# A change to a kernel

A Trainium2 kernel in Tile. Each change is traced through the code before it is run; then its result is given, and at the end why.

## The inputs

From the reference program:

~~~python
kernel_name = 'mk_gnn_preln_d1_gnn_r8_e6f850'
def setup_inputs(seed: int=0):
    np.random.seed(seed)
    _w = jnp.asarray
    def _rec_inputs():
        import jax
        import jax.numpy as jnp
        _gk = jax.random.key(seed)
        x = -0.000202 + 1 * jax.random.normal(jax.random.fold_in(_gk, 1), (12500, 128), jnp.float32)
        _s = jax.random.randint(jax.random.fold_in(_gk, 2), (200000,), 0, 12500, jnp.int32)
        _d = jax.random.randint(jax.random.fold_in(_gk, 3), (200000,), 0, 12500, jnp.int32)
        _loop = jnp.arange(12500, dtype=jnp.int32)
        src = jnp.concatenate([_s, _d, _loop])
        dst = jnp.concatenate([_d, _s, _loop])
        _o = jnp.argsort(dst, stable=True)
        src = src[_o]
        dst = dst[_o]
        edge_attr_20 = -8.62073e-06 + 0.999901 * jax.random.normal(jax.random.fold_in(_gk, 12), (412500, 20), jnp.float32)
        edge_weight = jax.random.uniform(jax.random.fold_in(_gk, 13), (412500,), jnp.float32, 0.0, 0.999999)
        return (x, src, dst, edge_attr_20, edge_weight)
    x, src, dst, edge_attr_20, edge_weight = _rec_inputs()
    def _L0_gnn_setup():
        import jax, jax.numpy as jnp
        import numpy as np
        N_ATOMS = 6250
        N_EDGES = 200000
        N_ATOM_BASIS = 128
        N_RBF = 20
        N_FILTERS = 128
        LOG2 = 0.6931471805599453
        def ssp(x):
            return jax.nn.softplus(x) - LOG2
        key = jax.random.key(seed)
        ks = jax.random.split(key, 16)
        x = jax.random.normal(ks[0], (N_ATOMS, N_ATOM_BASIS), dtype=jnp.float32)
        f_ij = jax.random.normal(ks[1], (N_EDGES, N_RBF), dtype=jnp.float32)
        rcut_ij = jax.random.uniform(ks[2], (N_EDGES,), dtype=jnp.float32)
        idx_i = jnp.sort(jax.random.randint(ks[3], (N_EDGES,), 0, N_ATOMS))
        idx_j = jax.random.randint(ks[4], (N_EDGES,), 0, N_ATOMS)
        s = lambda fi: 1.0 / np.sqrt(fi)
        W_in2f = jax.random.normal(ks[5], (N_ATOM_BASIS, N_FILTERS), dtype=jnp.float32) * s(N_ATOM_BASIS)
        W_f1 = jax.random.normal(ks[6], (N_RBF, N_FILTERS), dtype=jnp.float32) * s(N_RBF)
        b_f1 = jnp.zeros((N_FILTERS,), dtype=jnp.float32)
        W_f2 = jax.random.normal(ks[7], (N_FILTERS, N_FILTERS), dtype=jnp.float32) * s(N_FILTERS)
        b_f2 = jnp.zeros((N_FILTERS,), dtype=jnp.float32)
        W_o1 = jax.random.normal(ks[8], (N_FILTERS, N_ATOM_BASIS), dtype=jnp.float32) * s(N_FILTERS)
        b_o1 = jnp.zeros((N_ATOM_BASIS,), dtype=jnp.float32)
        W_o2 = jax.random.normal(ks[9], (N_ATOM_BASIS, N_ATOM_BASIS), dtype=jnp.float32) * s(N_ATOM_BASIS)
        b_o2 = jnp.zeros((N_ATOM_BASIS,), dtype=jnp.float32)
        return {'x': x, 'f_ij': f_ij, 'rcut_ij': rcut_ij, 'idx_i': idx_i, 'idx_j': idx_j, 'W_in2f': W_in2f, 'W_f1': W_f1, 'b_f1': b_f1, 'W_f2': W_f2, 'b_f2': b_f2, 'W_o1': W_o1, 'b_o1': b_o1, 'W_o2': W_o2, 'b_o2': b_o2}
    _L0_gnn_all = _L0_gnn_setup()
    _L0_gnn_in = {k: v for k, v in _L0_gnn_all.items() if k in ('W_in2f', 'W_f1', 'b_f1', 'W_f2', 'b_f2', 'W_o1', 'b_o1', 'W_o2', 'b_o2')}
    del _L0_gnn_all
    return {'x': x, 'src': src, 'dst': dst, 'edge_attr_20': edge_attr_20, 'edge_weight': edge_weight, 'L0_gnn_W_in2f': _L0_gnn_in['W_in2f'], 'L0_gnn_W_f1': _L0_gnn_in['W_f1'], 'L0_gnn_b_f1': _L0_gnn_in['b_f1'], 'L0_gnn_W_f2': _L0_gnn_in['W_f2'], 'L0_gnn_b_f2': _L0_gnn_in['b_f2'], 'L0_gnn_W_o1': _L0_gnn_in['W_o1'], 'L0_gnn_b_o1': _L0_gnn_in['b_o1'], 'L0_gnn_W_o2': _L0_gnn_in['W_o2'], 'L0_gnn_b_o2': _L0_gnn_in['b_o2']}
~~~

## The kernel

This version passes the check below. Parts that the changes do not touch are left out, as marked.

~~~python
from contextlib import ExitStack
import concourse.bass as bass
import concourse.tile as tile
from concourse import mybir
from concourse.ap import dram_disjoint_views
from concourse.masks import make_identity
from concourse._compat import with_exitstack
F32 = mybir.dt.float32
BF16 = mybir.dt.bfloat16
F16 = mybir.dt.float16
I32 = mybir.dt.int32
AF = mybir.ActivationFunctionType
ALU = mybir.AluOpType
PSUM = bass.MemoryType.PSUM
P = 128
TG = 16
CH = 512
NCHUNK = TG * P // CH
QT = CH // P
SEGS = (105, 36, 30, 19, 8, 4)
XK = 300
RW = P + 1
VIEWS = 16
BG = 8
ZR = 8
ZN = 1
WR = 42
PK = 2
HOLD = 16
WARM = 12
BACK = 8
SBP = 2
SBD = 2
UT = 9
BIG = float(1 << 11)
EPS = 1e-5
FIRST = 64
NEAR = 2 * P
SORT = (tuple(29 + i * 23 // 20 * 4 for i in range(43)) + tuple(range(225, 397, 4))
        + tuple(range(401, 505, 4)))
NS = len(SORT)
GR = 9
GJ = 3
EX = 16
SB3 = 3
MB = 8
EARLY = BACK
LATE = 66
FROM = 430
SW = 107
SF = 44
PRE = 8
def ceil_div(a, b):
    return -(-a // b)
# ... lines 55 to 79 left out
):
    nc = tc.nc
    N, D = x.shape
    NG = f_t.shape[0]
    RBF = w_f1.shape[0]
    FR = RBF * NCHUNK
    NT = NG * TG
    assert D == P and src_t.shape == (P, NT)
    NTILE = ceil_div(N, P)
    SUMT = ceil_div(N + P, P)
    parts = next(n for n in range(3, SUMT + 1) if SUMT % n == 0)
    const = ctx.enter_context(tc.tile_pool(name="const", bufs=1))
    NBLK = NTILE
    NFLAG = 6 * len(SEGS) + 9
    QB = QT * NBLK
    assert sum(SEGS) == NG
    NCH = ceil_div(n_edges, CH)
    LAST = ceil_div(n_edges - (NCH - 1) * CH, P)
    class Segment:
        def __init__(self, k):
            self.g0 = sum(SEGS[:k])
            self.c0 = self.g0 * NCHUNK
            self.c1 = min((self.g0 + SEGS[k]) * NCHUNK, NCH)
            own = [c * CH * N // n_edges for c in (self.c0, self.c1)]
            self.b0 = max(0, own[0] - P // 2) // (P * BG) * BG
# ... lines 105 to 109 left out
            def low(m):
                return max(0, int(m - 5 * m ** 0.5)) // ZR * ZR
            self.low = low(mean)
            self.low_last = low(mean * (N % P or P) / P)
            self.rows = self.row(NBLK)
            self.table = tc.dram_tile([self.rows, RW], F32, name=f"slots{k}")
# ... lines 116 to 118 left out
        def tiles(self, b):
            return self.T + (self.b0 <= b < self.b1)
        def row(self, b):
            return (b * self.T + min(max(b - self.b0, 0), self.b1 - self.b0)) * P
    def sbuf(name, shape, dtype=F32):
        return const.tile(shape, dtype, name=name)
    def spread(t, n):
        return t[:, None, :].to_broadcast([t.shape[0], n, P])
    QN = QT * P
    NQ = ceil_div(N, QN)
    NC = NG * NCHUNK
    NPART = ceil_div(NC, P)
    WP = 3 * WR
# ... lines 132 to 147 left out
    before = sbuf("before", [P, P])
# ... lines 149 to 154 left out
    after = sbuf("after", [P, P], F16)
# ... lines 156 to 179 left out
    ln = ctx.enter_context(tc.tile_pool(name="ln", bufs=2))
    state = ctx.enter_context(tc.tile_pool(name="state", bufs=1))
    early_room = state.tile([P, NTILE * P], F32, name="early_room", tag="agg")
# ... lines 183 to 192 left out
    NP = NC // PK
    heads = [slice(0, FIRST // PK), slice(FIRST // PK, NP)]
    shifts = [sbuf(f"shift{i}", [1, h.stop - h.start], I32) for i, h in enumerate(heads)]
    def early_row(k):
        return early_room[0:1, rows_at + k * NC:rows_at + k * NC + NP]
    first = early_row(0).bitcast(I32)
    base, last_w, strays, kept_in = (early_row(k) for k in range(1, 5))
    def load_x(q, lo=0, hi=QT):
        if q == 0:
            xb = ln.tile([P, QT, P], F32, name="xb")
# ... lines 203 to 205 left out
        n = min(QT, NTILE - q * QT)
        full = min(n, N // P - q * QT)
        xb = ln.tile([P, QT, P], F32, name="xb")
        if full < n:
            nc.vector.memset(xb[:, full:n, :], 0.0)
            nc.sync.dma_start(xb[:N % P, full, :], x[q * QN + full * P:N, :])
        if full:
            nc.sync.dma_start(xb[:, :full, :], x[q * QN:q * QN + full * P, :]
                              .rearrange("(c p) f -> p c f", p=P))
        return xb
    def first_load(i):
        h = heads[i]
        nc.sync.dma_start(first[:, h], dst_c[h.start * PK:h.stop * PK:PK, 0:1]
                          .rearrange("c o -> o c"))
    def runs(i):
        h = heads[i]
        c0 = h.start
        while c0 < h.stop:
            t = table_of[c0 * PK]
            c1 = next((c for c in range(c0, h.stop) if table_of[c * PK] != t), h.stop)
            yield c0, c1, t
            c0 = c1
    def bounds(i, engine):
        for c0, c1, t in runs(i):
            engine.memset(base[:, c0:c1], float(tables[t][0]))
            engine.memset(last_w[:, c0:c1], float(tables[t][1] - WR))
            yield
# ... lines 233 to 249 left out
    def part_load(k):
        c0, n = parts_c[k]
        nc.sync.dma_start(dc[k][:n, :], dst_c[c0:c0 + n, :])
        nc.sync.dma_start(d0_i[k][:n, :], dst_c[c0:c0 + n:PK, 0:1][:, None, :]
                          .to_broadcast([n // PK, PK, 1]))
    def relative(k, engine=nc.vector):
        n = parts_c[k][1]
        d0 = ln.tile([P, 1], F32, name="d0")
        engine.tensor_copy(d0[:n, :], d0_i[k][:n, :])
        if k == 0:
            engine.memset(d0[:SBP, :], 0.0)
        engine.tensor_scalar(rel[:n, k, :], dc[k][:n, :], d0[:n, :], None, op0=ALU.subtract)
    def rel_store(k):
        c0, n = parts_c[k]
        nc.sync.dma_start(rel_d[c0:c0 + n, :], rel[:n, k, :])
    def ranges(psum):
        ends = ln.tile([P, 2, NPART], F32, name="ends", bufs=1)
# ... lines 267 to 278 left out
        worst = ln.tile([P, 1], F32, name="worst_rel", bufs=1)
# ... lines 280 to 283 left out
    def direct(c, n=1):
        nc.sync.dma_start(dst_b[:, c * CH:(c + n) * CH],
                          dst_c[c:c + n, :].rearrange("c e -> (c e)")[None, :]
                          .to_broadcast([P, n * CH]))
# ... lines 288 to 326 left out
        nc.vector.scalar_tensor_tensor(after, ident, BIG, after, op0=ALU.mult, op1=ALU.add)
        nc.vector.tensor_scalar(rest_of, after, -1.0, 1.0, op0=ALU.mult, op1=ALU.add)
    def biases(psum):
        nc.vector.tensor_scalar(nbf1, bf1, -1.0, None, op0=ALU.mult)
        b12 = psum[:, 0, :]
        nc.tensor.matmul(b12, bf1.to_broadcast([P, P]), wf2, start=True, stop=True)
        nc.vector.tensor_add(bf12, b12, bf2)
    def late_loads():
        nc.sync.dma_start(wo1, w_o1)
        nc.sync.dma_start(wo2, w_o2)
        nc.sync.dma_start(bo1, b_o1[:, None])
        nc.sync.dma_start(bo2, b_o2[None, :].to_broadcast([P, P]))
    def late_biases(psum):
        nc.vector.tensor_scalar(nbo1, bo1, -1.0, None, op0=ALU.mult)
        b12 = psum[:, 0, :]
        nc.tensor.matmul(b12, bo1.to_broadcast([P, P]), wo2, start=True, stop=True)
        nc.vector.tensor_add(bo2, b12, bo2)
# ... lines 344 to 346 left out
    def make_h(q, psum, lo=0, hi=QT, hb=None, apart=False):
# ... lines 348 to 354 left out
        st = ln.tile([P, QT, 6], F32, name="st")
        mv = ln.tile([P, QT, 2], F32, name="mv")
# ... lines 357 to 361 left out
        rs = ln.tile([P, QT], F32, name="rs")
# ... lines 363 to 365 left out
        ve = ln.tile([P, QT], F32, name="ve")
        nc.vector.tensor_scalar(ve[:, ts], mv[:, ts, 1], EPS, -0.5, op0=ALU.add, op1=ALU.mult)
        r2 = ln.tile([P, QT], F32, name="r2")
# ... lines 369 to 381 left out
        xT = ln.tile([P, QT, P], F32, name="xT")
# ... lines 383 to 389 left out
        if hb is None:
            hb = ln.tile([P, QT, 3, P], BF16, name="hb")
# ... lines 392 to 417 left out
    def softplus_parts(a, r, z, bias):
        nc.scalar.activation(a, z, AF.Abs, bias=bias)
        nc.scalar.activation(r, z, AF.Relu, bias=bias)
    def softplus_end(a, r):
        softplus_logs(a)
        nc.vector.tensor_add(r, r, a)
    def softplus_logs(a):
        nc.scalar.activation(a, a, AF.Exp, scale=-1.0)
        nc.scalar.activation(a, a, AF.Ln, bias=half, scale=0.5)
    def x_pieces(t0, n):
        n0 = t0 * P
        full = min(n, N // P - t0)
        rest = N - n0 - full * P if full < n else 0
        pieces = []
        if full:
            pieces.append((P, slice(0, full), slice(n0, n0 + full * P)))
        if rest:
            pieces.append((rest, slice(full, n), slice(n0 + full * P, N)))
        return pieces
    def x_load(xo, pieces):
        for p, cs, rows in pieces:
            nc.sync.dma_start(xo[:p, cs, :], x[rows, :].rearrange("(c p) f -> p c f", p=p))
    def x_bias(xo, pieces, engine=nc.vector, b=bo2):
        for p, cs, rows in pieces:
            xi = xo[:p, cs, :]
            engine.tensor_add(xi, xi, spread(b[:p, :], xi.shape[1]))
    def finish(t0, n, sT, quad, psum, z, xo=None, v=None):
        pieces = x_pieces(t0, n)
        if xo is None:
            xo = quad.tile([P, QT, P], F32, name="xo", bufs=6)
# ... lines 448 to 451 left out
        a_n = quad.tile([P, CH], F32, name="a_out", tag="a", bufs=3)[:, :n * P]
        r_n = quad.tile([P, CH], F32, name="r_out", tag="r", bufs=3)[:, :n * P]
# ... lines 454 to 458 left out
        if v is None:
            v = psum.tile([P, QT, P], F32, name="v_out", tag="v", bufs=3)
# ... lines 461 to 470 left out
    def anyway(edge, quad, psum):
        none = edge.tile([P, SUMT // parts * P], F32, name="none", bufs=1)
# ... lines 473 to 476 left out
        with tc.For_i(0, NG, 1) as g:
            f = edge.tile([P, CH], F32, name="f")
# ... lines 479 to 482 left out
            for name, t in (("src", src_t), ("dst", dst_t)):
                e = edge.tile([P, TG], I32, name=name)
                nc.sync.dma_start(e, t[:, bass.ds(g * TG, TG)])
                ends.append(e)
            rcut = edge.tile([P, TG], F32, name="rcut")
            nc.sync.dma_start(rcut, rcut_t[:, bass.ds(g * TG, TG)])
            src = edge.tile([P, TG], F32, name="src_f")
            nc.vector.tensor_copy(src, ends[0])
            a = edge.tile([P, NCHUNK, CH], F32, name="a")
            r = edge.tile([P, NCHUNK, CH], F32, name="r")
            for c in range(NCHUNK):
                z = psum.tile([P, 2, CH], F32, name="z")[:, 0, :]
# ... lines 495 to 498 left out
            count = edge.tile([P, TG], F32, name="count")
            other = edge.tile([P, TG], F32, name="other")
            row = edge.tile([P, TG], I32, name="row")
            for t in range(TG):
                c, i = divmod(t, QT)
                nodes = psum.tile([P, P], F32, name="nodes")
                nc.tensor.transpose(nodes, src[:, t:t + 1].to_broadcast([P, P]), ident)
                same = quad.tile([P, P], F32, name="same")
                nc.vector.tensor_scalar(same, nodes, src[:, t:t + 1], rcut[:, t:t + 1],
                                        op0=ALU.is_equal, op1=ALU.mult)
                mark = quad.tile([P, P], F32, name="mark")
# ... lines 510 to 518 left out
                near = quad.tile([P, 3, P], BF16, name="near")
# ... lines 520 to 522 left out
                v = psum.tile([P, P], F32, name="v", bufs=3)
                nc.tensor.matmul(v, r[:, c, i * P:(i + 1) * P], wf2, start=True, stop=True)
                hg = quad.tile([P, P], F32, name="hg")
                nc.vector.tensor_add(hg, near[:, 1, :], near[:, 2, :])
                nc.vector.tensor_add(hg, hg, near[:, 0, :])
                m = quad.tile([P, P], F32, name="m")
                nc.vector.tensor_add(m, v, bf2)
                nc.vector.tensor_mul(m, m, hg)
                acc = psum.tile([P, P], F32, name="acc")
                nc.tensor.matmul(acc, same, m, start=True, stop=True)
                o = quad.tile([P, P], F32, name="o")
# ... lines 534 to 537 left out
        for t0 in range(0, NTILE, QT):
            n = min(QT, NTILE - t0)
            o = quad.tile([P, QT, P], F32, name="s_out")
            nc.sync.dma_start(o[:, :n, :], sums[t0 * P:(t0 + n) * P, :].rearrange("(c p) f -> p c f", p=P))
            tps = psum.tile([P, QT, P], F32, name="t_out", tag="nodes")
            for i in range(n):
                nc.tensor.transpose(tps[:, i, :], o[:, i, :], ident)
            sT = quad.tile([P, QT, P], F32, name="sT")
            nc.scalar.activation(sT[:, :n, :], tps[:, :n, :], AF.Copy)
            z = psum.tile([P, 2, CH], F32, name="z_out", tag="z")[:, 0, :]
            for _ in finish(t0, n, sT[:, :n, :].rearrange("p c f -> p (c f)"), quad, psum, z):
                pass
    with tc.tile_pool(name="edge", bufs=2) as edge, tc.tile_pool(
        name="quad", bufs=3
    ) as quad, tc.tile_pool(name="state_ps", bufs=1, space=PSUM) as state_ps:
        NB = 2
        SB = 8
        counts = state_ps.tile([P, CH], F32, name="counts")
        free = counts[:, :QB]
        count_ps = counts[:, QB:QB + P // 2].bitcast(BF16)
        z_ps = [state_ps.tile([P, CH], F32, name=f"z{i}") for i in range(2)]
        free_v = free.rearrange("p (b t) -> p t b", t=QT)
        def bank(name):
            return state_ps.tile([P, QT, P], F32, name=name)
# ... lines 562 to 564 left out
        def clear(seg):
            todo = []
            def put(b, e, low):
                half = seg.tiles(b) * P // 2
                v = seg.views[VIEWS][seg.row(b):seg.row(e), :].rearrange(
                    "(r c) f -> r (c f)", c=half)
                for q in range(0, 2 * (e - b), P):
                    n = min(P, 2 * (e - b) - q)
                    for r in range(low, half - low, ZN * ZR):
                        w = min(ZN * ZR, half - low - r)
                        todo.append((
                            v[q:q + n, r * RW:(r + w) * RW].rearrange("r (k f) -> r k f", f=ZR * RW),
                            zero[:n, None, :].to_broadcast([n, w // ZR, ZR * RW])))
            full = (NBLK - 1) // BG * BG
            for b, e in ((0, seg.b0), (seg.b0, min(seg.b1, full)), (seg.b1, full)):
                if b < e:
                    put(b, e, seg.low)
            for b in range(full, NBLK):
                low = seg.low if b < NBLK - 1 else seg.low_last
                half = seg.tiles(b) * P // 2
# ... lines 585 to 591 left out
        def covered(inst, back=0):
            if len(sigs) > back + FREE:
                tc.add_manual_dep(inst.ins, sigs[-1 - back].ins.name,
                                  mybir.DependencyInfo(mybir.DependencyClass.Sync,
                                                       mybir.DependencyReason.DATA),
                                  reason="one signal of TensorE for all of a step")
            return inst
        sigs = []
        def behind(inst, k, i):
            if k - BACK >= 0:
                tc.add_manual_dep(inst.ins, puts[k - BACK][i],
                                  mybir.DependencyInfo(mybir.DependencyClass.Sync,
                                                       mybir.DependencyReason.DATA),
                                  reason="pace of the scatters")
        class Columns:
            def __init__(self, seg, i):
                self.seg = seg
                g = seg.g0 + i * SB
                self.w = w = min(SB, ceil_div(seg.c1, NCHUNK) - g) * TG
                cols = slice(g * TG, g * TG + w)
                self.src_i = edge.tile([P, SB * TG], I32, name="src_i", bufs=3)
                nc.sync.dma_start(self.src_i[:, :w], src_t[:, cols])
                self.rcut = edge.tile([P, SB * TG], F32, name="rcut", bufs=3)
                nc.sync.dma_start(self.rcut[:, :w], rcut_t[:, cols])
                self.work = self.pieces()
            def edges(self):
                w, src_i = self.w, self.src_i
                part = edge.tile([P, SB * TG], I32, name="part")
# ... lines 620 to 622 left out
                self.blk = edge.tile([P, SB * TG], F32, name="blk", bufs=3)
                nc.vector.tensor_copy(self.blk[:, :w], part[:, :w])
                yield
                self.blk16 = edge.tile([P, SB * TG], BF16, name="blk16", bufs=3)
# ... lines 627 to 631 left out
                self.place = edge.tile([P, SB * TG], F32, name="place", bufs=3)
                nc.vector.tensor_copy(self.place[:, :w], src_i[:, :w])
                yield
            def starts(self, engine=nc.vector, lo=0, hi=None):
                seg = self.seg
                hi = hi or self.w
                blk, w = self.blk[:, lo:hi], hi - lo
                row = edge.tile([P, 3, SB * TG], F32, name="row_of", bufs=1)
# ... lines 640 to 655 left out
                if lo == 0:
                    self.start = edge.tile([P, SB * TG], F32, name="start", bufs=3)
# ... lines 658 to 668 left out
            def pieces(self):
                yield from self.edges()
                yield from self.starts()
        all_columns = {}
        later = []
        def columns_of(seg, i):
            key = segs.index(seg), i
            if key not in all_columns:
                all_columns[key] = Columns(seg, i)
            return all_columns[key]
        class Group:
            def __init__(self, g):
                self.g = g
                self.seg = next(s for s in segs if s.g0 * NCHUNK <= g * NCHUNK < s.c1)
                self.n = min(NCHUNK, NCH - g * NCHUNK)
                if g % NB == 0:
                    f = edge.tile([P, NB, CH], F32, name="f")
# ... lines 686 to 694 left out
                self.rel = edge.tile([P, NCHUNK, CH], BF16, name="rel", bufs=4)
# ... lines 696 to 703 left out
            def feed(self, b, queue):
                queue.dma_start(kept["f"][:FR, b, :],
                                f_t[self.g + b].rearrange("j k n -> (j k) n"))
            def near_by(self):
                g, rows = self.g, P if self.g * NCHUNK < SBP else WP
                c0 = SBD if g == 0 else 0
                nc.sync.dma_start(self.rel[:rows, c0:, :],
                                  rel_d[g * NCHUNK + c0:(g + 1) * NCHUNK, :][None, :, :]
                                  .to_broadcast([rows, NCHUNK - c0, CH]))
            def rows(self, c):
# ... lines 714 to 725 left out
                at = k // PK - heads[i].start
                if not kept.get("starts"):
                    top = tables[t][1]
                    n = next((n for n in range(1, HOLD) if at + n == shifts[i].shape[1]
                              or tables[table_of[k + n * PK]][1] != top), HOLD)
                    _, starts = nc.values_load_multi_w_load_instructions(
                        shifts[i][0:1, at:at + n], engines=[mybir.EngineType.SP],
# ... lines 733 to 736 left out
                self.near[c] = edge.tile([WP, P], BF16, name="near", bufs=8)
# ... lines 738 to 740 left out
            def sorted_load(self, c, s):
                t = edge.tile([P, 2 * CH + 4 * QT], BF16, name="sorted", bufs=2)
                nc.sync.dma_start(t[:63, CH:2 * CH], s_rows[s * SW + SF:(s + 1) * SW, :])
                nc.sync.dma_start(t[:WP, :CH], s_rows[s * SW:s * SW + WR, :][:, None, :]
                                  .to_broadcast([WR, 3, CH]))
                cols = t[:, 2 * CH:].bitcast(F32)
                nc.sync.dma_start(cols, s_cols[s * P:(s + 1) * P, :])
                self.sorted[c] = t[:63, CH:2 * CH], t[:WP, :CH], cols
            def col(self, t):
                return t[:, self.at]
            def hidden(self, c, n=2):
                for k in range(c, c + n):
                    if k in self.sorted:
                        for i in range(3):
                            kept["mm"] = nc.tensor.matmul(z_ps[k % 2], wst[:, i, :],
                                                          self.sorted[k][0],
                                                          start=i == 0, stop=i == 2)
                        continue
                    kept["mm"] = nc.tensor.matmul(z_ps[k % 2], wf1z[:FR, k, :], self.f[:FR],
                                                  start=True, stop=True)
            def hidden_log(self, c, n=2):
                for k in range(c, c + n):
                    self.a[k] = quad.tile([P, CH], F32, name="a", bufs=3)
                    nc.scalar.activation(self.a[k], z_ps[k % 2], AF.Abs, bias=bf1)
                    softplus_logs(self.a[k])
            def hidden_end(self, c, n=2):
                for k in range(c, c + n):
                    self.r[k] = quad.tile([P, CH], F32, name="r", bufs=3)
                    nc.vector.scalar_tensor_tensor(self.r[k], z_ps[k % 2], nbf1, self.a.pop(k),
                                                   op0=ALU.max, op1=ALU.add)
            def blocks(self, c):
# ... lines 772 to 775 left out
                inb = quad.tile([P, NBLK, QT], F16, name="inb", bufs=4)
                nc.vector.tensor_tensor(
# ... lines 778 to 780 left out
                    op=ALU.is_equal)
                if self.g * NCHUNK + c == NCH - 1 and LAST < QT:
                    nc.vector.memset(inb[:, :, LAST:], 0.0)
                self.inb[c] = inb.rearrange("p b t -> p (b t)")
            def rank(self, c):
                seg = self.seg
                if c == 0:
                    self.top = edge.tile([P, TG], F32, name="top")
                    self.slot = edge.tile([P, TG], I32, name="slot", bufs=8)
# ... lines 790 to 798 left out
            def rank_end(self, c):
# ... lines 800 to 808 left out
                elif k == seg.cleared - 1 and seg.cleared > seg.c0:
                    later.append(self.cleared_limits(self.used(c)))
                if c == self.n - 1 or self.g < SLOW:
                    w = slice(c * QT if self.g < SLOW else 0, (c + 1) * QT)
                    top = self.top[:, w]
# ... lines 814 to 819 left out
            def pass_on(self):
                nc.tensor.matmul(free, rest_of, kept["inb"], start=False, stop=False,
                                 skip_group_check=True)
            def used(self, c):
                used = state.tile([1, QT, NBLK], F32, name="used")
                nc.vector.scalar_tensor_tensor(
                    used, kept["inb"][0:1, :].rearrange("p (b t) -> p t b", t=QT), 1.0 - BIG,
                    free_v[0:1], op0=ALU.mult, op1=ALU.add)
                return used
            def cleared_limits(self, used):
                seg = self.seg
                self.limit(6 * len(segs), ALU.is_gt, seg.low, used[:, :, :NBLK - 1])
                yield
                self.limit(6 * len(segs) + 1, ALU.is_gt, seg.low_last, used[:, :, NBLK - 1:])
# ... lines 834 to 849 left out
            def limit(self, k, op, bound, used):
                ext = state.tile([1, 1], F32, name="ext")
                nc.vector.tensor_reduce(ext, used, axis=mybir.AxisListType.XY,
                                        op=ALU.max if op == ALU.is_gt else ALU.min)
                nc.vector.tensor_scalar(bad[:, k:k + 1], ext, float(bound), None, op0=op)
            def window(self, c):
                k = self.g * NCHUNK + c
                if k in SORT:
                    self.at_w = self.sorted[c][1]
                    return
                n, of_row = (P, pidx) if k < SBP else (WP, prow)
                rel = dst_b[:, k * CH:(k + 1) * CH] if k < SBD else self.rel[:n, c, :]
                at = quad.tile([P, CH], BF16, name="at")
                nc.vector.tensor_scalar(at[:n, :], rel, of_row[:n, :], None, op0=ALU.is_equal)
                self.at_w = at[:n, :]
            def bias(self, c, at=0):
                v = v_free.pop(at)
                if "parts" in kept:
                    kept["mm"] = nc.tensor.matmul(v, ones_b.to_broadcast([P, P]),
                                                  spread(bias_w, QT), start=True, stop=False,
                                                  skip_group_check=True)
                    return v
                nc.scalar.activation(v, spread(bf12, QT), AF.Copy)
                return v
            def value(self, c, v):
                r = self.r.pop(c)
                k = self.g * NCHUNK + c - 1
                for i in range(QT):
                    mm = nc.tensor.matmul(v[:, i, :], r[:, i * P:(i + 1) * P], wf2,
                                          start=False, stop=True, skip_group_check=True)
                    if i in (1, 2):
                        behind(mm, k, k % 2 + 2 * (i - 1))
                kept["mm"] = mm
                return v
# ... lines 884 to 903 left out
            def picked(self, c, ps):
                hg = quad.tile([P, QT, P], F32, name="hg")
# ... lines 906 to 912 left out
                o = quad.tile([P, QT, RW], F32, name="o", bufs=BACK)
# ... lines 914 to 920 left out
            def message(self, c, v, hg):
                nc.vector.tensor_mul(self.o[c][:, :, :P], v, hg)
            def scatter(self, c, after=None):
# ... lines 924 to 933 left out
                for i in range(LAST if self.g * NCHUNK + c == NCH - 1 else QT):
# ... lines 935 to 942 left out
                    if i == 0 and after is not None:
                        tc.add_manual_dep(
# ... lines 945 to 948 left out
                    if i == 0 and self.g * NCHUNK + c == self.seg.cleared:
                        for name in self.seg.clears:
                            tc.add_manual_dep(
# ... lines 952 to 955 left out
        class Collect:
            def __init__(self, seg, extra=()):
# ... lines 958 to 960 left out
                while b < NBLK:
                    T = seg.tiles(b)
                    n = next(n for n in (4, 2, 1) if n == 1 or n * T <= UT and b % n == 0
                             and b + n <= NBLK and seg.tiles(b + n - 1) == T
                             and not any(i in extra for i in range(b, b + n)))
# ... lines 966 to 972 left out
            def tiles(self, b):
                return self.seg.tiles(b) + (GR if b in self.extra else 0)
            def gathers(self, u):
                b, _, t0, _ = self.units[u]
                return t0 == self.seg.tiles(b)
            def gather(self, u):
                assert "idx" in kept
                m = edge.tile([P, UT, RW], F32, name="m", bufs=MB)
                b = self.units[u][0]
                load = nc.gpsimd.indirect_dma_start(
                    out=m.rearrange("p t f -> p (t f)")[:, :GR * RW], out_offset=None,
                    in_=s_msgs[:, :],
                    in_offset=bass.IndirectOffsetOnAxis(ap=idx[:, b:b + 1], axis=0))
                covered(load, 0)
                self.m[u] = m
            def load(self, u):
                if u >= len(self.units) or self.gathers(u):
                    return
                b, nb, t0, nt = self.units[u]
                T, r = self.seg.tiles(b), self.seg.row(b)
                m = edge.tile([P, UT, RW], F32, name="m", bufs=MB)
# ... lines 994 to 1000 left out
            def compare(self, u, engine=nc.vector):
                _, nb, _, nt = self.units[u]
                n = nb * nt
                to = edge.tile([P, UT, P], F32, name="to", bufs=4)
# ... lines 1005 to 1021 left out
            def add(self, u, j0=0, j1=None):
# ... lines 1023 to 1028 left out
                for j in range(j0, j1):
# ... lines 1030 to 1033 left out
                    kept["mm"] = nc.tensor.matmul(
                        self.acc[b // QT][:, i, :], m[:, j, :P], to[:, j, :],
                        start=t == 0, stop=t == self.tiles(b) - 1)
                    if t == self.tiles(b) - 1 and (i == QT - 1 or b == NBLK - 1):
                        self.done.append(b)
                        owed.append(self)
            def room(self, q):
                kept["turn"] = kept.get("turn", -1) + 1
                if "rest" in kept and kept["turn"] % 3 == 2:
                    return v_ps[0]
                assert "idx" in kept or kept["turn"] % 2 == 0
                return banks[kept["turn"] % (3 if "rest" in kept else 2)]
            def ends(self, u):
                b0, nb, t0, nt = self.units[u]
                b = b0 + nb - 1
                return t0 + nt == self.tiles(b) and (b % QT == QT - 1 or b == NBLK - 1)
            def keep(self):
                for b in self.done:
                    b0 = b // QT * QT
                    acc = self.acc.pop(b // QT)
                    if "agg" not in kept:
                        kept["agg"] = state.tile([P, NBLK, P], F32, name="agg")
                    sums_b = kept["agg"][:, b0:b + 1, :]
                    if self.seg is segs[0]:
                        nc.scalar.activation(sums_b, acc[:, :b + 1 - b0, :], AF.Copy)
                    else:
                        nc.vector.tensor_add(sums_b, sums_b, acc[:, :b + 1 - b0, :])
                self.done = []
        def sorting():
# ... lines 1063 to 1065 left out
            def room(name, ring, n):
                shape = [P, UT, RW] if ring == "m" else [P, UT, P]
                t = edge.tile(shape, F32, name=name, tag=ring, bufs=n)
                return t.rearrange("p t f -> p (t f)")
# ... lines 1070 to 1101 left out
            def load(i):
                s0 = i * SB3
                n = min(SB3, NS - s0)
                if n > 0:
                    nc.sync.dma_start(f_in[i % 2][:, :n * QT, :],
                                      s_f[:, s0 * QT:(s0 + n) * QT, :])
# ... lines 1108 to 1166 left out
            def mark(s):
                nc.vector.tensor_tensor(
                    inb, count_ps[:, None, :nb].to_broadcast([P, QT, nb]),
                    blk[:, s * QT:(s + 1) * QT, None].to_broadcast([P, QT, nb]),
                    op=ALU.is_equal)
            def columns():
                for j in range(QT):
                    nc.tensor.matmul(bank[:, 408 + 2 * j:410 + 2 * j], rows[:SW, j * P:(j + 1) * P],
                                     pick2[:SW, :], start=True, stop=True)
            def columns_end(s):
                nc.scalar.activation(xs, bank[:, 408:408 + 2 * QT], AF.Copy)
                nc.sync.dma_start(s_cols[s * P:(s + 1) * P, :], xs)
            mark(0)
            for s in range(NS):
# ... lines 1181 to 1217 left out
                nc.vector.tensor_scalar(hot[0][:, 0, :], iota, pos[:, 0:1], None, op0=ALU.is_equal)
                if not kept.get("tabled"):
                    yield "end"
                for t in range(1, QT):
# ... lines 1222 to 1238 left out
        def indices():
            nb = NBLK
            bank = banks[1].rearrange("p t f -> p (t f)")
            lo = 10960
            full = state_room[:nb, lo:lo + P]
            ranks = state_room[:nb, lo + P:lo + P + GJ * NS].rearrange("p (j s) -> p j s", s=NS)
            lo += P + GJ * NS
# ... lines 1246 to 1263 left out
            for j in range(2, GJ + 1):
                nc.vector.scalar_tensor_tensor(extra, n_t, float(GR * j), extra,
                                               op0=ALU.is_gt, op1=ALU.add)
            nc.vector.scalar_tensor_tensor(full[:, :NS], places[:nb, :NS], float(CH), start,
                                           op0=ALU.mult, op1=ALU.add)
            yield
            nc.tensor.matmul(r0, extra, tri[:NS, :NS], start=True, stop=True)
            nc.tensor.matmul(total, extra, ones16[:NS, :], start=True, stop=True)
            for j in range(1, GJ + 1):
                nc.vector.tensor_scalar(junk[:, j - 1, :], nall, float(GR * j), None, op0=ALU.is_gt)
                nc.vector.tensor_scalar(values[:, j - 1, :], full[:, :NS], GR * j - dummy, None,
                                        op0=ALU.add)
            yield
# ... lines 1277 to 1283 left out
            nc.tensor.matmul(bank[:1, 484:485], over[:, 0:1], ones[:nb, :], start=True, stop=True)
            nc.vector.memset(full[:, NS:], 0.0)
            yield
            nc.vector.tensor_copy(bad[:, 6 * len(segs) + 2:6 * len(segs) + 3], bank[:1, 484:485])
            for r in range(EX):
                nc.vector.scalar_tensor_tensor(junk, ranks, float(r + 1), values,
                                               op0=ALU.is_equal, op1=ALU.mult,
                                               accum_out=full[:, NS + r:NS + r + 1])
                if r % 3 == 2:
                    yield
            nc.vector.tensor_scalar(full[:, NS:], full[:, NS:], dummy, None, op0=ALU.add)
            yield
            nc.tensor.transpose(bank[:, :nb], full, ident[:nb, :nb])
            nc.vector.tensor_copy(idx, bank[:, :nb])
            kept["idx"] = True
        def presorts():
            yield from sorting()
            yield from indices()
        groups = {}
        NEXT = table_of.index(1) - 1
        LC, PIECES = 20, 2
        LG, LW, LR, LZ, LL, EZ = 12, 6, 6, 4, 3, 2
        DELAY, BEYOND = BACK + 1, 10
        HEAD, SLOW, FREE, RA, RB = 8, 5, 12, 2, 6
        STAGES, ROWS = (1,3,2,0,0,0,1,1,1,1), {2:NEXT,12:NCH}
        def of(k):
            return groups[k // NCHUNK], k % NCHUNK
        hgs, ats, vs, bs = {}, {}, {}, {}
        owed = []
        made = {}
        def part(name, upto, make):
            for j in range(made.get(name, -1) + 1, min(upto, NCH - 1) + 1):
                make(*of(j))
                made[name] = j
        def rows(g, c):
            g.rows(c)
        def blocks(g, c):
            g.blocks(c)
        def hidden(g, c):
            assert made.get("end", -1) >= g.g * NCHUNK + c - 2
            g.hidden(c, 1)
        def hidden_log(g, c):
            g.hidden_log(c, 1)
        def hidden_end(g, c):
            g.hidden_end(c, 1)
        def window(g, c):
            g.window(c)
            ats[g.g * NCHUNK + c] = g.at_w
        def group(j):
            if j not in groups and j < NG:
                groups[j] = Group(j)
        def ranks(j):
            if 0 <= j < NCH and j not in SORT:
                g, c = of(j)
                g.rank(c)
                yield
                g.rank_end(c)
        tops, ps = [], {}
        waiting = []
        LAG, PACED = 1, 24
        def ahead(k):
            return k + min(LR, RA + max(k, 0) // RB)
        ORDER, FIRST_ORDER = "TMHPRXEBCKSAVUZWJL", "MTBHVPWENISLJZRU"
        LATE_ORDER, LATER = "EMTBCKHAVSPIWJZRLU", 430
        def step(k, units=(), order=None):
            def has(j):
                return 0 <= j < NCH
            def message(j):
                if j in vs:
                    g, c = of(j)
                    g.message(c, vs[j], hgs.pop(j))
                    v_free.append(vs.pop(j))
                    waiting.append(j)
                    scatter()
            def scatter():
                while waiting:
                    j = waiting[0]
                    paced = PACED <= j and k < NCH - PACED // 2
                    if paced and j > k - LAG:
                        return
                    g, c = of(waiting.pop(0))
                    g.scatter(c, sigs[-1] if paced else None)
            def keep():
                for c in owed:
                    c.keep()
                owed.clear()
            def tops_of():
                for r in tops:
                    for _ in r:
                        pass
                tops.clear()
            def midway():
                if kept.get("want") == "mid":
                    kept["want"] = next(before_all, "mid")
            def compares():
                for c, u in units:
                    c.compare(u)
            def scaled():
                if k + 1 in ps:
                    g, c = of(k + 1)
                    hgs[k + 1] = g.picked(c, ps[k + 1])
                    v_free.append(ps.pop(k + 1))
            def valued():
                if k + 1 in bs:
                    g, c = of(k + 1)
                    vs[k + 1] = g.value(c, bs.pop(k + 1))
            def summed():
                for c, u, j0, j1 in jobs.get(k, ()):
                    c.add(u, j0, j1)
            def picked():
                if has(k + 2) and k + 2 in ats:
                    g, c = of(k + 2)
                    ps[k + 2] = v_free.pop(0)
                    g.pick(c, ats.pop(k + 2), ps[k + 2])
            def biased():
                if has(k + 2) and k + 2 not in bs and k + 2 not in vs:
                    g, c = of(k + 2)
                    bs[k + 2] = g.bias(c)
            def biased_next():
                if has(k + 1) and k + 1 not in bs and k + 1 not in vs:
                    g, c = of(k + 1)
                    bs[k + 1] = g.bias(c, 0 if "parts" in kept else -1)
            def columns():
                for _ in range(PIECES if k > 2 else 3):
                    while later and next(later[0], "end") == "end":
                        later.pop(0)
            def ranked():
                upto = max(made["rank"], ahead(k))
                ready = [ranks(j) for j in range(made["rank"] + 1, upto + 1)]
                made["rank"] = upto
                for r in ready[:-1]:
                    for _ in r:
                        pass
                for r in ready[-1:]:
                    next(r, None)
                    tops.append(r)
            def signal():
                sigs.append(kept["mm"])
            if order == "M":
                return message(k)
            for d in (2, 0):
                if k + d >= LC - NCHUNK and (k + d) % NCHUNK == 0 and k + d + LC < NCH:
                    g = (k + d + LC) // NCHUNK
                    seg = next(s for s in segs if g < s.g0 + SEGS[segs.index(s)])
                    if (g - seg.g0) % SB == 0:
                        cols = columns_of(seg, (g - seg.g0) // SB)
                        if d == 0:
                            later.append(cols.work)
            for j in range(max(groups) + 1, min(k + LG, 2 * k + 8) // NCHUNK + 1):
                group(j)
            part("rows", min(k + LW, kept.get("rows", NCH)), rows)
            for c, u in units:
                c.load(u + AHEAD)
            for c, u in due_gathers.get(k, ()):
                c.gather(u)
            parts = {
                "E": lambda: part("end", min(k + EZ, made["log"]), hidden_end),
                "M": lambda: message(k),
                "N": lambda: message(k + 1),
                "T": tops_of,
                "X": midway,
                "B": lambda: part("blocks", ahead(k + 1), blocks),
                "C": compares,
                "K": keep,
                "H": scaled,
                "V": valued,
                "S": summed,
                "P": picked,
                "I": biased,
                "A": biased_next,
                "W": lambda: part("window", k + 3, window),
                "J": columns,
                "Z": lambda: part("hidden", min(k + LZ, made["end"] + 2), hidden),
                "R": ranked,
                "L": lambda: part("log", min(k + LL, made["hidden"]), hidden_log),
                "U": signal,
            }
            if k == LATER:
                assert "idx" in kept
                del kept["parts"]
            for p in order or (FIRST_ORDER if k < HEAD else ORDER if k < LATER else LATE_ORDER):
                parts[p]()
        zeros = {}
        units = {}
        jobs = {}
        collects = []
        share = [sum(seg.tiles(b) for b in range(NBLK)) for seg in segs[:-3]]
        extras = [[] for _ in segs]
        for b in range(NBLK):
            i = max((i for i in range(len(share)) if i or b >= LATE),
                    key=lambda i: share[i] * (b + 1) / sum(share) - len(extras[i]))
            extras[i].append(b)
        collects = [Collect(seg, e) for seg, e in zip(segs, extras)]
        AHEAD = 3
        clears = [(seg, d) for seg in segs for d in clear(seg)]
        due = [seg.cleared - 20 if seg is segs[0] else seg.c0 - 10 for seg in segs]
        todo = [sum(seg is s for s, _ in clears) for seg in segs]
        t0, i = 8, 0
        while i < len(segs):
            j = max(range(i, len(segs)), key=lambda j: sum(todo[i:j + 1]) / (due[j] - t0))
            n = sum(todo[i:j + 1])
            for m in range(n):
                zeros.setdefault(t0 + m * (due[j] - t0) // n, []).append(clears.pop(0))
            t0, i = due[j], j + 1
        at = [min(max(seg.c1 + DELAY, FROM), NCH) for seg in segs[:-1]]
        work = [sum(c.tiles(b) for b in range(NBLK)) for c in collects[:-1]]
        end = NCH + BEYOND
        share = [0.5 if k < SORT[-1] else 1.0 if k < NCH else 1.6 for k in range(end + 200)]
        upto = [sum(share[:k]) for k in range(end + 200)]
        at, end = [upto[k] for k in at], upto[end]
        rate = {}
        while len(rate) < len(at):
            n = len(at) - len(rate)
            j = max(range(n), key=lambda j: sum(work[j:n]) / (end - at[j]))
            for i in range(j, n):
                rate[i] = sum(work[j:n]) / (end - at[j])
            end = at[j]
        pos, k = 0.0, 0
        jobs = {}
        for i, c in enumerate(collects[:-1]):
            for u, (_, nb, _, nt) in enumerate(c.units):
                n = nb * nt
                for j in range(n):
                    pos = max(pos, at[i])
                    k = max(k, next(k for k in range(FROM, len(upto)) if upto[k] > pos))
                    work_k = jobs.setdefault(k, [])
                    if work_k and work_k[-1][:2] == (c, u):
                        work_k[-1] = c, u, work_k[-1][2], j + 1
                    else:
                        work_k.append((c, u, j, j + 1))
                    if j == 0:
                        units.setdefault(k - 1, []).append((c, u))
                    pos += 1 / rate[i]
                if c.ends(u):
                    k += 1
        for k in range(min(units), max(jobs) + 1):
            jobs.setdefault(k, [])
            units.setdefault(k, [])
        due_gathers = {}
        for k in sorted(units):
            for c, u in units[k]:
                if c.gathers(u):
                    due_gathers.setdefault(max(k - EARLY, SORT[-1] + 4), []).append((c, u))
        def x_ahead(homes, engine, b):
            pending = []
            for q, xo in homes:
                n = min(QT, NTILE - q * QT)
                pieces = x_pieces(q * QT, n)
                x_load(xo, pieces)
                xs[q] = xo
                pending.append((xo, pieces))
                yield
                yield
                if len(pending) > 2:
                    x_bias(*pending.pop(0), engine, b)
            for w in pending:
                yield
                x_bias(*w, engine, b)
        def as_quad(t):
            return t.rearrange("p (c f) -> p c f", f=P)
        xs = {}
        NX, NOW = 6, 5
        def early_homes():
            for q in range(NX):
                if q < 4:
                    yield q, ln.tile([P, QT, P], F32, name="xo", tag=("xb", "xT")[q // 2],
                                     bufs=2)
                else:
                    t = ln.tile([P, QT, 3, P], BF16, name="xo", tag="hb", bufs=2)
                    yield q, as_quad(t.rearrange("p c k f -> p (c k f)")[:, :2 * CH].bitcast(F32))
        def late_homes():
            for q in range(NX, NX + 12, 2):
                if q < NX + 8:
                    t = edge.tile([P, NCHUNK, CH], BF16, name="xr", tag="rel", bufs=4)
                    t = t.rearrange("p c e -> p (c e)").bitcast(F32)
                else:
                    t = edge.tile([P, NB, CH], F32, name="xf", tag="f")
# ... lines 1561 to 1563 left out
            for q in range(NX + 12, NX + 14):
                yield q, quad.tile([P, QT, P], F32, name="xh", tag="hg")
            for q in range(NX + 14, NQ):
                t = quad.tile([P, QT, RW], F32, name="xm", tag="o", bufs=BACK)
                yield q, t[:, :, :P]
        def bias_parts():
            t, w = hb0[:, 0, 2, :], ln.tile([P, QT, P], F32, name="xT")[:, 0, :]
# ... lines 1571 to 1600 left out
        def side():
            others = rest()
            for i in range(1000):
                if i % 9 == 0 and 2 + i // 9 < NQ:
                    quads.append(make_h(2 + i // 9, banks[0], apart=i > 0))
                for m in list(quads):
                    if next(m, 1):
                        quads.remove(m)
                if i >= 5 and next(others, 1) and not quads and 2 + i // 9 >= NQ:
                    kept["tabled"] = True
                    return
                yield
        with tc.manual_schedule():
# ... lines 1614 to 1689 left out
            before_all = presorts()
            for k in range(0, max(NCH, max(units) + 1)):
                for seg, d in zeros.get(k, ()):
                    seg.clears.append(nc.sync.dma_start(*d).ins.name)
                now = units.get(k, ())
                for c, u in now:
                    if u == 0:
                        for i in range(AHEAD):
                            c.load(i)
                if k == NCH:
                    kept["rest"] = True
                step(k, now)
# ... lines 1702 to 1712 left out
                if k > NEXT - 3:
                    next(aside, None)
                if k >= PRE and kept.get("want") != "mid":
                    kept["want"] = next(before_all, "mid")
                if k >= XK:
# ... lines 1718 to 1721 left out
            worst = state.tile([1, 1], F32, name="worst")
# ... lines 1723 to 1740 left out
            def stages(q):
                for d in (1, 2, 3, 4, 5):
                    if 0 <= q - d < NQ:
                        next(outs[q - d], None)
            def x_next(u):
                for w in x_due.pop(u - 3, ()):
                    x_bias(*w, nc.gpsimd, bo2)
                if u % 3 < 2 and NOW < len(late):
                    w = late.pop(NOW)
                    x_load(*w)
                    x_due[u] = [w]
# ... lines 1752 to 1781 left out
    with tc.If(missed > 0):
        with tc.tile_pool(name="any_e", bufs=2) as edge, tc.tile_pool(
            name="any_q", bufs=2
        ) as quad, tc.tile_pool(name="any_ps", bufs=1, space=PSUM) as psum:
            anyway(edge, quad, psum)
_WEIGHTS = ["W_in2f", "W_f1", "b_f1", "W_f2", "b_f2", "W_o1", "b_o1", "W_o2", "b_o2"]
def kernel(**inputs):
# ... lines 1789 to 1796 left out
    def padded(a, spread=0):
        more = np.arange(pad, dtype=a.dtype) * spread % x.shape[0]
        return np.concatenate([np.asarray(a), more.astype(a.dtype)])
    def by_partition(a):
        return np.ascontiguousarray(a.reshape(-1, P).T)
# ... lines 1802 to 1805 left out
    def chosen(a):
        a = a.reshape(-1, QT, P, *a.shape[1:])[chunks]
        return np.ascontiguousarray(np.moveaxis(a, 2, 0).reshape(P, NS * QT, *a.shape[3:]))
# ... lines 1809 to 1826 left out
    args = [
        nc.dram_tensor(f"in_{k}", a.shape, mybir.dt.from_np(a.dtype), kind="ExternalInput").ap()
        for k, a in arrays.items()
    ]
    args.append(nc.dram_tensor("out_0", x.shape, F32, kind="ExternalOutput").ap())
# ... lines 1832 to 1836 left out
~~~

## The check

Each version is built for the chip and then run in the instruction-level simulator with its race detector on. The run must end, and the outputs must be finite and agree with the reference within bounds. A version can fail by a data race, a semaphore race, a deadlock, NaN or inf, wrong values, a read of memory that it has not written, or a refusal by the build. The simulator fills memory that was never written with NaN and refuses most reads of bytes that still belong to an earlier tile. Tile gives a tile its slot at its first write; tiles of one tag take their slots in the order in which the code first writes them, while other ready work may be reordered; a deadlock over slots is found when the kernel is built.

## Change 1, to the kernel above

~~~diff
--- before.py
+++ after.py
@@ -1345,6 +1345,7 @@
             return k + min(LR, RA + max(k, 0) // RB)
         ORDER, FIRST_ORDER = "TMHPRXEBCKSAVUZWJL", "MTBHVPWENISLJZRU"
         LATE_ORDER, LATER = "EMTBCKHAVSPIWJZRLU", 430
+        END_ORDER = "EMTBKHAVSCPIWJZRLU"
         def step(k, units=(), order=None):
             def has(j):
                 return 0 <= j < NCH
@@ -1461,7 +1462,8 @@
             if k == LATER:
                 assert "idx" in kept
                 del kept["parts"]
-            for p in order or (FIRST_ORDER if k < HEAD else ORDER if k < LATER else LATE_ORDER):
+            for p in order or (FIRST_ORDER if k < HEAD else ORDER if k < LATER
+                               else LATE_ORDER if k < NCH else END_ORDER):
                 parts[p]()
         zeros = {}
         units = {}
@@ -1499,7 +1501,7 @@
                 rate[i] = sum(work[j:n]) / (end - at[j])
             end = at[j]
         pos, k = 0.0, 0
-        jobs = {}
+        jobs, full = {}, {}
         for i, c in enumerate(collects[:-1]):
             for u, (_, nb, _, nt) in enumerate(c.units):
                 n = nb * nt
@@ -1515,7 +1517,8 @@
                         units.setdefault(k - 1, []).append((c, u))
                     pos += 1 / rate[i]
                 if c.ends(u):
-                    k += 1
+                    full[k] = full.get(k, 0) + 1
+                    k += k < NCH or full[k] > 1
         for k in range(min(units), max(jobs) + 1):
             jobs.setdefault(k, [])
             units.setdefault(k, [])
~~~

### Trace

1. The hunks.
   - `END_ORDER` is a new string of step parts.
   - The step loop uses it when `k >= NCH`. This touches the order of compares (`to`, bufs=4) against adds (PSUM accumulators).
   - `full` is a new dict of Python counters.
   - `k += k < NCH or full[k] > 1` replaces `k += 1`. This touches `jobs`, `units`, the turns in `room`, `self.done`, and the rings `to` and `m`.

2. Letters. `LATE_ORDER` is E M T B C K H A V S P I W J Z R L U. `END_ORDER` has the same 18, with C moved from before K to after S. Nothing is dropped or doubled.

3. Does an add still follow its compare? `units.setdefault(k - 1, [])` files the compare one step before the first add at k. C at k-1 precedes S at k in any order of letters, so the move alone cannot put an add before its compare.

4. Sizes: NCH = ceil(412500/512) = 806, NBLK = 98, 25 accumulator quads per collect. Five collects are scheduled, so turns are 0 to 124 and the fifth starts at turn 100. For k < 806 the increment is 1 as before. From 806, the first end leaves k alone and the second moves it.

5. Can a third accumulator meet an unread one? At most two quads end in a step. Both wait in `done`. K of the next step precedes S, so both are copied before another quad starts. `keep` loops over all of `done`; `owed` holding one collect twice only calls it again with an empty list. Banks then rotate over `banks[0]`, `banks[1]` and `v_ps[0]`, so two adjacent turns differ.

6. Does the switch from two banks to three break that? A quad of turn t begun before 806 sits in `banks[t % 2]`. If it ended at 806, the next would begin in the same step with `(t+1) % 3`. For t = 98 both give 0; for t = 99 both give 1: an overwrite before the copy. The schedule decides.

7. `upto` is 554.5 at 805, 555.5 at 806, and `end` is 571.5. T is left out. An estimate from edge counts gives about 15, 6, 6, 4, 2 tiles per block, plus one for own blocks and 9 for gathers. Works are about 1814, 909, 909, 408 and 206, with a common rate near 11.9. The fifth collect then starts near position 554.2. Quad 98 (about 20 tiles) ends near 553.5, in step 804 or 805. Quad 99 has 8 tiles, 0.67 of position. If 98 ends in 804, 99 starts and ends in 805; if in 805, the old increment puts 99 at 806. Quad 99 does not straddle. A straddle by 98 would need a rate above about 12.7; T of 16 and 7 in the first two gives about 12.5. On this estimate the collision is avoided, though narrowly.

8. Is `v_ps[0]` free? At k = 805 `message` returns the last value tile, and valued needs `k + 1` below NCH. The "rest" flag is set at 806, so no value tile shares it.

9. `to` slots (4). At 805, C precedes S: one live unit of quad 99 plus two for 806 makes 3. With T = 2, a quad is one unit of 8 tiles; two quads use 1.34 of position against 1.6 per step, so k runs ahead. Steps 806 to 816 take 22 quads. The own blocks 88 to 95 have T = 3, two blocks per unit, so two quads make 4 units in step 817. Their compares run in step 816 after S has issued the adds of 816. Four slots suffice; with C before S, two more would be live. The new order closes this.

10. `m` slots (8). At 816, loads precede S. Units 20 and 21 await adds, 22 to 24 are loaded, and 25 and 26 are loaded ahead; `load` returns past the end. That is 7. At 805, the `u == 0` branch loads 0 to 2, then 3 and 4, beside quad 99's unit: 6.

11. Gathers: extras go only to the first three collects, so `due_gathers` is unaffected after 806 for the fifth.

12. Fewer tail steps: `range(0, max(NCH, max(units) + 1))` now stops near 819 instead of about 831. Generators advanced per step lie partly in omitted lines, and whether they need those steps is not printed. The last `keep` is likewise omitted; `done` may hold either one or two entries.

13. Weighing: the riskiest new access is the second quad's `start=True` matmul in the step where the first ended. `room` with three banks and K before S closes it, except at turns 98 or 99 across step 806, which the estimate avoids. The `to` ring fits exactly through C after S. The forecast is a pass, with doubt from the estimated T and the omitted tail.

Verdict before the run: it passes the check (chance of passing: 74 in 100).

### Result

The version passed the check. It also gave the right result on a Trainium2 chip.

## Why change 1 passed

A near version deadlocked:

~~~text
DeadlockException: Deadlock detected!
Tile to_49968 (needed by I-49969, InstTensorTensor from kernel.py::1013) is waiting for a slot of tag 'to' (without tag= or offset=, a tile's tag is its name) of pool 'edge' (bufs=4); all of that tag's slots are held by to_49938, to_49962, to_49964, to_49966.
If the tiles on a line above must be live at the same time, raise bufs= for their tag or give some of them another tag.
  line 1833, in kernel: with tile.TileContext(nc) as tc:
~~~

From that version to this one:

~~~diff
--- before.py
+++ after.py
@@ -1346,4 +1346,5 @@
         ORDER, FIRST_ORDER = "TMHPRXEBCKSAVUZWJL", "MTBHVPWENISLJZRU"
         LATE_ORDER, LATER = "EMTBCKHAVSPIWJZRLU", 430
+        END_ORDER = "EMTBKHAVSCPIWJZRLU"
         def step(k, units=(), order=None):
             def has(j):
@@ -1462,5 +1463,6 @@
                 assert "idx" in kept
                 del kept["parts"]
-            for p in order or (FIRST_ORDER if k < HEAD else ORDER if k < LATER else LATE_ORDER):
+            for p in order or (FIRST_ORDER if k < HEAD else ORDER if k < LATER
+                               else LATE_ORDER if k < NCH else END_ORDER):
                 parts[p]()
         zeros = {}
~~~

The tightest place is the `to` ring. `compare` allocates it with `bufs=4`, and a slot is freed only after the unit's matmuls in `add` have read it. `units.setdefault(k - 1, [])` puts the compare one step before the first add. So with C ahead of S, as in `LATE_ORDER`, this step's compares are written ahead of the adds that read the tiles compared last step; those adds are on TensorE and need not wait for C, unless they start in a bank that K, behind C on VectorE, has yet to copy.

The near version already packed two quads into a tail step, and kept C ahead of S there. Its message fits that: `to_49968` is refused while `to_49938`, `to_49962`, `to_49964` and `to_49966` hold the four slots. By their ids, one holder likely comes from the step before and three from the current C, whose fourth compare then waits. The add that frees `to_49938` is in S, on TensorE, but it starts in a bank whose previous sum K has yet to copy, and K stands behind C on VectorE. The message names the holders, not the blocking order; that part is read from the code.

`END_ORDER = "EMTBKHAVSCPIWJZRLU"`, chosen from `k >= NCH`, puts C behind K, so on VectorE the copies that the earlier units' adds need precede the new first writes. K still precedes S, so sums that ended in the previous step are copied before `room` hands out another bank. The deciding rule comes from the code and the message: with each engine's order fixed by `manual_schedule`, a first write that has to wait for a slot may not stand, on its engine, ahead of work that the readers of that slot's tile need, unless another slot of that tag can come free without that work.

The trace in hindsight. The forecast was right, and step 9 looked at the right ring, but what decided it is C after K, both on VectorE, rather than C after S. Its near-order count, "two more would be live", is one in code order: the message's ids suggest one earlier holder and four new compares, which fits if the other earlier unit's adds, on TensorE, had already run and freed its tile. Steps 7 and 9 rest on estimated tile counts, since the lines that set T are left out, and step 12 on the omitted tail. The pass in the simulator and the right result on the chip settle for this build that the ring fits and that no harmful bank overlap or missed tail work appeared. They do not confirm the estimated positions or the margin at the switch to three banks.

To carry over. When a schedule packs more work into a step, count for each tag the tiles left unread from the step before plus those written before their readers are issued, compare that with `bufs`, and where it is more, ask whether a waiting first write stands on its engine ahead of work that those readers need. Do it at the busiest step and with the parts in their actual order.
